# Causal grouped-query attention followed by shared and top-2 routed experts

A Trainium2 kernel in raw Bass, and a series of changes to it. Each change is traced through the code, then its result is given.

The attention part handles four batches of 16 steps, one step for each pair of a 128-row query tile and a key head group, and a lookahead list adds projections and transposes for later steps, and the output projection of an earlier tile, as "fills" through two `shared` PSUM banks. PE multiplies and transposes, ACT writes high parts and exponentials, DVE writes low parts, row maxima and statistics, and Pool raises to the power -0.5 and scales the probabilities. `all_steps` issues the first `PEEL` steps of the first batch as straight code, then runs a `Fori` loop that carries each batch into the next, and ends with the last batch's remaining steps. Counting semaphores such as `s_fill`, `s_drain`, `s_hi`, `s_rms` and `s_rstd` order the engines, with the expected values computed by `count`. A second part loads the stored rows, routes them to experts and adds the results by indirect DMA.

## The inputs

The reference program's inputs, by name, type and shape:

~~~text
L0_attn_x: float32 [4, 512, 256]
L0_attn_Wq: float32 [256, 2048]
L0_attn_Wk: float32 [256, 512]
L0_attn_Wv: float32 [256, 512]
L0_attn_Wo: float32 [2048, 256]
L0_attn_gq: float32 [128]
L0_attn_gk: float32 [128]
L0_ffn_w_router: float32 [8, 256]
L0_ffn_wg: float32 [8, 640, 256]
L0_ffn_wu: float32 [8, 640, 256]
L0_ffn_wd: float32 [8, 256, 640]
L0_ffn_sg: float32 [2, 640, 256]
L0_ffn_su: float32 [2, 640, 256]
L0_ffn_sd: float32 [2, 256, 640]
~~~

## The kernel

This version passes the check below. Parts that the changes do not touch are left out, as marked.

~~~python
import concourse.bass as bass
from concourse import mybir
from contextlib import ExitStack
from math import sqrt
F32 = mybir.dt.float32
F32R = mybir.dt.float32r
ALU = mybir.AluOpType
ACT = mybir.ActivationFunctionType
AX = mybir.AxisListType
P = 128
BATCH, SEQ, HID = 4, 512, 256
HEADS, KV, D = 16, 4, 128
GROUP = HEADS // KV
QT = SEQ // P
KT = HID // P
TILES = BATCH * QT
GW = GROUP * D
STEPS = QT * KV
LAG = 2
RAW = 6
NEG = -1.0e30
def lookahead(i, g):
    if g == 0:
        return ([("V", i, 0)] if i else []) + [("Q", i, 2), ("QT", i, 1)]
    if g == 1:
        return [("XT", i + 1, 0), ("Q", i, 3), ("QT", i, 2)]
    if g == 2:
        return [("WO", i - 1, 0)] + ([] if i else [("V", i, 0)]) + [("K", i + 1, 0), ("Q", i + 1, 0), ("QT", i, 3)]
    return [("KT", i + 1, 0), ("Q", i + 1, 1), ("QT", i + 1, 0)]
FIRST_FILLS = [("XT", 0, 0), ("K", 0, 0), ("Q", 0, 0), ("KT", 0, 0), ("Q", 0, 1), ("QT", 0, 0)]
NFIRST = len(FIRST_FILLS)
HIGH_FILLS = ("XT", "V", "QT", "KT")
def fills_before(u, kinds=("XT", "V", "QT", "KT", "K", "Q", "WO")):
    return sum(kind in kinds for v in range(u) for kind, _, _ in lookahead(v // KV, v % KV))
def flips_before(u):
    return sum(v // KV + 1 for v in range(u))
FILLS, HIGHS, SQUARES, FLIPS = fills_before(STEPS), fills_before(STEPS, HIGH_FILLS), fills_before(STEPS, ("K", "Q")), flips_before(STEPS)
NORMS = 2 * QT
assert FILLS % 2 == 0 and FLIPS % 2 == 0
HIGHS0, SQUARES0, NORMS0 = 3, 3, 1
PEEL = KV
def count(batch, per_batch, within):
    reg, after = batch
    return reg * per_batch + after * per_batch + within
def before_step(batch, u, back):
    reg, after = batch
    if u >= back:
        return batch, u - back
    if isinstance(reg, int) and reg + after == 0:
        return None
    return (reg, after - 1), u - back + STEPS
def all_steps(engine, step):
    for u in range(PEEL):
        step((0, 0), u)
    with engine.Fori(0, BATCH - 1) as b:
        for u in range(PEEL, STEPS):
            step((b, 0), u)
        for u in range(PEEL):
            step((b, 1), u)
    for u in range(PEEL, STEPS):
        step((0, BATCH - 1), u)
def norms_before(u):
    return (u + 1) // 2
def build_attention(nc, x, wq, wk, wv, wo, gq, gk, x_next, x2_dram, x2n_dram, slots_dram, out):
    ctx = ExitStack()
    with ctx:
        def sb(name, shape, dt=F32):
            return ctx.enter_context(nc.sbuf_tensor(name, shape, dt))
        def bank(name):
            return ctx.enter_context(nc.psum_tensor(name, [P, 512], F32))
        def sem(name):
            return ctx.enter_context(nc.semaphore(name))
        def f32(ap):
            return ap.bitcast(F32)
        KV_COLS, ALL_COLS = 2 * KV * D, (2 * KV + HEADS) * D
# ... lines 76 to 122 left out
        s_x2n, s_stored = sem("s_x2n"), [sem("s_stored0"), sem("s_stored1")]
        CREDIT = 4
        def probs_of(u, h):
            n_keys = (u // KV + 1) * P
            return probs[:, (u - 1) % (LAG + 1), h, 0:n_keys] if u else probs_first[:, h, :]
        block = ctx.enter_context(nc.Block())
        PIECES, POOL_PIECES = 10, 6
        def piece_parts(n):
            if n < 6:
                k, c = n % 2, n // 2 * 1024
                return w_hi[:, k, c:c + 1024], w_lo[:, k, c:c + 1024]
            h = (n - 6) * 4
            return (wo_hi[:, h:h + 4, :].rearrange("p h n -> p (h n)"),
                    wo_lo[:, h:h + 4, :].rearrange("p h n -> p (h n)"))
        @block.sync
        def _(sp):
            for free in s_stored:
                sp.sem_inc(free, 32)
            for i in range(QT):
                sp.dma_start(x_tok[:, i, :], x[i * P:(i + 1) * P, :]).then_inc(s_x[i], 16)
                if i == 0:
                    sp.dma_start(gains[:, 0:1], gq).then_inc(s_gain, 16)
                    sp.dma_start(gains[:, 1:2], gk).then_inc(s_gain, 16)
            for n in range(PIECES):
                if n >= RAW:
                    sp.wait_ge(s_w_lo, n - RAW + 1)
                slot = raw[:, n % RAW, :]
                if n < 2:
                    rows = slice(n * P, (n + 1) * P)
                    sp.dma_start(slot[:, 0:512], wk[rows, :]).then_inc(s_raw[n % RAW], 16)
                    sp.dma_start(slot[:, 512:1024], wv[rows, :]).then_inc(s_raw[n % RAW], 16)
                elif n < 6:
                    k, c = n % 2, (n // 2 - 1) * 1024
                    sp.dma_start(slot, wq[k * P:(k + 1) * P, c:c + 1024]).then_inc(s_raw[n % RAW], 32)
                else:
                    h = (n - 6) * 4
                    sp.dma_start(slot.rearrange("p (h n) -> p h n", h=4),
                                 wo[h * P:(h + 4) * P, :].rearrange("(h p) n -> p h n", p=P)
                                 ).then_inc(s_raw[n % RAW], 32)
            sp.wait_ge(s_const, 8)
            for a in range(BT):
                sp.dma_start(slots_dram.rearrange("(t a p) n -> a p t n", p=P, a=BT)[a],
                             empty[:, a, :].unsqueeze(1).to_broadcast([P, BLOCKS, WIDE])).then_inc(s_zero, 16)
            sp.dma_start(out[TILES * P:, :].rearrange("(t p) n -> p t n", p=P), empty[:, :, 0:HID]
                         ).then_inc(s_zero, 16)
            with sp.Fori(0, BATCH) as b:
                for i in range(QT):
                    sp.wait_ge(s_x2n, b * QT + i + 1)
                    sp.dma_start(x2_dram[bass.ds(b * SEQ + i * P, P), :], x2[:, i % 2, :]).then_inc(s_stored[i % 2], 16)
                    sp.dma_start(x2n_dram[bass.ds(b * SEQ + i * P, P), :],
                                 x2n[:, i % 2, :]).then_inc(s_stored[i % 2], 16)
                    nxt = x_next[bass.ds(b * SEQ + i * P, P), :]
                    sp.dma_start(x_tok[:, i, :], nxt).then_inc(s_x[i], 16)
            for stored in s_stored:
                sp.wait_ge(stored, 32 + TILES // 2 * 32)
            for i in range(QT):
                sp.wait_ge(s_x[i], (BATCH + 1) * 16)
            sp.wait_ge(s_zero, 3 * 16)
        @block.gpsimd
        def _(pool):
            pool.memset(ident[:, :], 0.0).then_inc(s_const, 1)
            pool.memset(mask[:, :], 0.0).then_inc(s_const, 1)
            pool.memset(power[:, :], -0.5).then_inc(s_const, 1)
            pool.memset(empty[:, :, 0:WIDE - 1], 0.0).then_inc(s_const, 1)
            for a in range(BT):
                pool.iota(empty[:, a, WIDE - 1:WIDE].bitcast(mybir.dt.int32), pattern=[[0, 1]],
                          base=TILES * P + a * P, channel_multiplier=1).then_inc(s_const, 1)
            pool.wait_ge(s_const, 6)
            pool.affine_select(out=ident[:, :], in_=ident[:, :], compare_op=ALU.not_equal, fill=1.0,
                               base=0, pattern=[[-1, P]], channel_multiplier=1).then_inc(s_const, 1)
            diagonal = mask[:, SEQ - P:SEQ]
            pool.affine_select(out=diagonal, in_=diagonal, compare_op=ALU.is_ge, fill=NEG,
                               base=0, pattern=[[-1, P]], channel_multiplier=1).then_inc(s_const, 1)
            def layernorm_scale(n):
                pool.wait_ge(s_eps, n)
                pool.tensor_tensor(rstd[:, 0:1], mv_eps[:, 0:1], power[:, 0:1], ALU.pow).then_inc(s_rstd, 1)
            def rms_scale(slot, n):
                pool.wait_ge(s_rms_eps, n)
                pool.tensor_tensor(rq[:, slot, :], ssq_eps[:, :], power[:, :], ALU.pow).then_inc(s_rms, 1)
            layernorm_scale(1)
            rms_scale(KV, 1)
            rms_scale(0, 2)
            rms_scale(1, 3)
            for n in range(POOL_PIECES, PIECES):
                pool.wait_ge(s_w_hi, n + 1)
                high, lo_ = piece_parts(n)
                pool.tensor_tensor(lo_, raw[:, n % RAW, :], f32(high), ALU.subtract).then_inc(s_wo_lo, 1)
            with pool.Fori(0, BATCH) as b:
                def small_scales(u):
                    i, g = u // KV, u % KV
                    squares_now = b * SQUARES + SQUARES0 + fills_before(u, ("K", "Q"))
                    if g % 2 == 0:
                        layernorm_scale(b * NORMS + NORMS0 + norms_before(u) + 1)
                    if g == 2:
                        rms_scale(KV, squares_now + 1)
                    rms_scale((g + 2) % KV, squares_now + 1 + (g == 2))
                for u in range(STEPS):
                    if u:
                        small_scales(u - 1)
                    for h in range(GROUP):
                        if h % 2 == 0:
                            pool.wait_ge(s_rinv, b * 2 * STEPS + 2 * u + h // 2 + 1)
                        row = probs_of(u, h)
                        scale = rinv[:, u, h:h + 1].to_broadcast([P, (u // KV + 1) * P])
                        pool.tensor_tensor(row, row, scale, ALU.mult).then_inc(s_probs, 1)
                small_scales(STEPS - 1)
            layernorm_scale(BATCH * NORMS + NORMS0 + 1)
        @block.scalar
        def _(act):
            def split_weights(n):
                act.wait_ge(s_raw[n % RAW], 32 * (n // RAW + 1))
                nc.scalar.activation(piece_parts(n)[0], raw[:, n % RAW, :], ACT.Copy).then_inc(s_w_hi, 1)
            def fill(kind, i, g, n, parity):
                src = shared[parity]
                act.wait_ge(s_fill, n + 1)
                if kind == "XT":
                    nc.scalar.activation(xnT_hi[:, i % 2, :], src[:, 0:HID], ACT.Copy).then_inc(s_hi, 1)
                elif kind == "V":
                    nc.scalar.activation(v_hi[:, i, :], src[:, :], ACT.Copy).then_inc(s_hi, 1)
                elif kind == "QT":
                    nc.scalar.activation(qT_hi[:, g % 2, :], src[:, :], ACT.Copy).then_inc(s_hi, 1)
                elif kind == "KT":
                    s = i % QT * P
                    nc.scalar.activation(kT_hi[:, :, s:s + P], src[:, :].rearrange("p (g k) -> p g k", g=KV),
                                         ACT.Copy, scale=gscale[:, 0:1]).then_inc(s_hi, 1)
            def square(kind, g, n, squared, parity):
                tok = k_tok[:, :] if kind == "K" else q_tok[:, g % 2, :]
                act.wait_ge(s_drain, n + 1)
                if not isinstance(squared, int) or squared >= 2:
                    act.wait_ge(s_ssq, squared - 1)
                nc.scalar.activation(squares[:, parity, :], tok, ACT.Square).then_inc(s_sq, 1)
            for n in range(4):
                split_weights(n)
            act.wait_ge(s_gscale, 1)
            squared = 0
            for n, (kind, i, g) in enumerate(FIRST_FILLS):
                if kind in HIGH_FILLS:
                    fill(kind, i, g, n, n % 2)
                else:
                    square(kind, g, n, squared, squared % 2)
                    squared += 1
                if n == 2:
                    split_weights(4)
                if n == 4:
                    split_weights(5)
            for n in range(POOL_PIECES, PIECES):
                split_weights(n)
            def exps(batch, u, pair):
                act.wait_ge(s_nbias, count(batch, 2 * STEPS, 2 * u + pair + 1))
                for h in (2 * pair, 2 * pair + 1):
                    row = probs_of(u, h)
                    nc.scalar.activation(row, row, ACT.Exp, bias=nbias[:, u, h:h + 1],
                                         scale=rq[:, u % KV, h:h + 1],
                                         accum_out=rowsum[:, u, h:h + 1]).then_inc(s_exp, 1)
            def flip_hi(batch, u, j):
                t = flips_before(u) + j
                act.wait_ge(s_flip, count(batch, FLIPS, t + 1))
                nc.scalar.activation(pT_hi[:, j, :], flip[t % 2][:, :], ACT.Copy).then_inc(s_pT_hi, 1)
            def mixed_hi(batch, u):
                act.wait_ge(s_mixed, count(batch, STEPS, u + 1))
                g = u % KV
                nc.scalar.activation(oT_hi[:, g * GW:(g + 1) * GW], mixed[:, :], ACT.Copy).then_inc(s_oT_hi, 1)
            def step(batch, u):
                mixing = before_step(batch, u, LAG)
                keys = mixing[1] // KV + 1 if mixing else 0
                exps(batch, u, 0)
                for j in range(min(2, keys)):
                    flip_hi(*mixing, j)
                todo = lookahead(u // KV, u % KV)
                if todo[0][0] not in HIGH_FILLS:
                    exps(batch, u, 1)
                for m, (kind, i, g) in enumerate(todo):
                    n = NFIRST + fills_before(u) + m
                    if kind in HIGH_FILLS:
                        fill(kind, i, g, count(batch, FILLS, n), n % 2)
                    if m == 0 and kind in HIGH_FILLS:
                        exps(batch, u, 1)
                for j in range(2, keys):
                    flip_hi(*mixing, j)
                squared = SQUARES0 + fills_before(u, ("K", "Q"))
                for m, (kind, i, g) in enumerate(todo):
                    if kind in ("K", "Q"):
                        square(kind, g, count(batch, FILLS, NFIRST + fills_before(u) + m),
                               count(batch, SQUARES, squared), squared % 2)
                        squared += 1
                if mixing:
                    mixed_hi(*mixing)
# ... lines 310 to 315 left out
        def _(dve):
            holds = [0]
            def hold():
                nc.vector.memset(junk[0:1, holds[0] % 96:holds[0] % 96 + 1], 0.0)
                holds[0] += 1
            def low(out_, src, high, sem_):
                nc.vector.tensor_tensor(out_, src, f32(high), ALU.subtract).then_inc(sem_, 1)
            def split_weights(n):
                dve.wait_ge(s_w_hi, n + 1)
                high, lo_ = piece_parts(n)
                low(lo_, raw[:, n % RAW, :], high, s_w_lo)
            def layernorm_stats(src, n):
                nc.vector.bn_stats(stats[:, :], src).then_inc(s_bn, 1)
                dve.wait_ge(s_bn, n)
                hold()
                nc.vector.bn_aggr(mv[:, 0:2], stats[:, :]).then_inc(s_var, 1)
                dve.wait_ge(s_var, n)
                nc.vector.tensor_scalar(mv_eps[:, 0:1], mv[:, 1:2], 1e-5, None, ALU.add).then_inc(s_eps, 1)
            def layernorm_apply(out_, src, n, sem_):
                dve.wait_ge(s_rstd, n)
                nc.vector.tensor_scalar(out_, src, mv[:, 0:1], rstd[:, 0:1],
                                        ALU.subtract, ALU.mult).then_inc(sem_, 1)
            def sum_squares(slot, parity, n):
                dve.wait_ge(s_sq, n)
                nc.vector.tensor_reduce(ssq[:, slot, :],
                                        squares[:, parity, :].rearrange("p (h d) -> p h d", d=D),
                                        AX.X, ALU.add).then_inc(s_ssq, 1)
                dve.wait_ge(s_ssq, n)
                if not isinstance(n, int) or n > 1:
                    dve.wait_ge(s_rms, n - 1)
                nc.vector.tensor_scalar(ssq_eps[:, :], ssq[:, slot, :], 1.0 / D, 1e-6,
                                        ALU.mult, ALU.add).then_inc(s_rms_eps, 1)
            def normalise_keys(n_stat, n):
                dve.wait_ge(s_rms, n_stat)
                nc.vector.tensor_tensor(kn[:, :].rearrange("p (g d) -> p g d", d=D),
                                        k_tok[:, :].rearrange("p (g d) -> p g d", d=D),
                                        rq[:, KV, :].unsqueeze(2).to_broadcast([P, KV, D]),
                                        ALU.mult).then_inc(s_kn, 1)
            def fill(kind, i, g, n, parity, hi):
                src = shared[parity]
                if kind in ("K", "Q"):
                    dve.wait_ge(s_fill, n + 1)
                    tok = k_tok[:, :] if kind == "K" else q_tok[:, g % 2, :]
                    nc.vector.tensor_copy(tok, src[:, :]).then_inc(s_drain, 1)
                    return
                dve.wait_ge(s_hi, hi)
                if kind == "XT":
                    low(xnT_lo[:, i % 2, :], src[:, 0:HID], xnT_hi[:, i % 2, :], s_drain)
                elif kind == "V":
                    low(v_lo[:, i, :], src[:, :], v_hi[:, i, :], s_drain)
                elif kind == "QT":
                    low(qT_lo[:, g % 2, :], src[:, :], qT_hi[:, g % 2, :], s_drain)
                elif kind == "KT":
                    s = i % QT * P
                    nc.vector.scalar_tensor_tensor(
                        out=kT_lo[:, :, s:s + P], in0=src[:, :].rearrange("p (g k) -> p g k", g=KV),
                        scalar=gscale[:, 0:1], in1=f32(kT_hi[:, :, s:s + P]),
                        op0=ALU.mult, op1=ALU.subtract).then_inc(s_drain, 1)
            for s_ring in (s_max, s_pT, s_oT):
                dve.sem_inc(s_ring, CREDIT)
# ... lines 376 to 386 left out
            for n, (kind, i, g) in enumerate(FIRST_FILLS):
                highs += kind in HIGH_FILLS
                fill(kind, i, g, n, n % 2, highs)
                if kind in ("K", "Q"):
                    squared += 1
                    sum_squares(KV if kind == "K" else g, (squared - 1) % 2, squared)
                    if kind == "K":
                        normalise_keys(1, 1)
                if n == 2:
                    split_weights(4)
                if n == 4:
                    split_weights(5)
            dve.wait_ge(s_wo_lo, PIECES - POOL_PIECES)
            def row_max(batch, u, h):
                n_keys, p = (u // KV + 1) * P, u * GROUP + h
                dve.wait_ge(s_scores, count(batch, GROUP * STEPS, p + 1))
                hold()
                nc.vector.tensor_tensor_reduce(
                    out=probs_of(u, h), in0=scores[p % 3][:, 0:n_keys],
                    in1=mask[:, SEQ - n_keys:SEQ], scale=1.0, scalar=-3.0e38, op0=ALU.add, op1=ALU.max,
                    accum_out=rowmax[:, u, h:h + 1]).then_inc(s_max, 1)
            def exp_bias(batch, u, pair):
                cols = slice(2 * pair, 2 * pair + 2)
                dve.wait_ge(s_max, count(batch, GROUP * STEPS, CREDIT + u * GROUP + 2 * pair + 2))
                if pair == 0:
                    dve.wait_ge(s_rms, count(batch, SQUARES, 2 + u + u // KV))
                nc.vector.scalar_tensor_tensor(
                    out=nbias[:, u, cols], in0=rowmax[:, u, cols], scalar=-1.0,
                    in1=rq[:, u % KV, cols], op0=ALU.mult, op1=ALU.mult).then_inc(s_nbias, 1)
            def row_inverse(batch, u, pair):
                cols = slice(2 * pair, 2 * pair + 2)
                dve.wait_ge(s_exp, count(batch, GROUP * STEPS, u * GROUP + 2 * pair + 2))
                nc.vector.reciprocal(rinv[:, u, cols], rowsum[:, u, cols]).then_inc(s_rinv, 1)
            def flip_low(batch, u, j):
                t = flips_before(u) + j
                dve.wait_ge(s_pT_hi, count(batch, FLIPS, t + 1))
                low(pT_lo[:, j, :], flip[t % 2][:, :], pT_hi[:, j, :], s_pT)
            def mixed_low(batch, u):
                g = u % KV
                dve.wait_ge(s_oT_hi, count(batch, STEPS, u + 1))
                low(oT_lo[:, g * GW:(g + 1) * GW], mixed[:, :], oT_hi[:, g * GW:(g + 1) * GW], s_oT)
            def residual(batch, i, n, parity, norm):
                dve.wait_ge(s_fill, n + 1)
                dve.wait_ge(s_zero, 3 * 16)
                dve.wait_ge(s_stored[i % 2], count(batch, QT * 16, (i // 2 + 1) * 32))
                nc.vector.tensor_tensor(x2[:, i % 2, :], shared[parity][:, 0:HID], x_tok[:, i, :],
                                        ALU.add).then_inc(s_drain, 1)
                dve.wait_ge(s_drain, n + 1)
                hold()
                layernorm_stats(x2[:, i % 2, :], norm)
            def step(batch, u):
                i, g = u // KV, u % KV
                mixing, mixed_ = before_step(batch, u, LAG), before_step(batch, u, LAG + 1)
                keys = mixing[1] // KV + 1 if mixing else 0
                finished = before_step(batch, u, KV)
                norm = NORMS0 + norms_before(u)
                row_max(batch, u, 0)
                row_max(batch, u, 1)
                exp_bias(batch, u, 0)
                if mixed_:
                    mixed_low(*mixed_)
                row_max(batch, u, 2)
                row_max(batch, u, 3)
                exp_bias(batch, u, 1)
                if g == 1:
                    layernorm_apply(xn[:, :], x_tok[:, (i + 1) % QT, :], count(batch, NORMS, norm), s_xn)
                if g == 3:
                    if finished:
                        layernorm_apply(x2n[:, (i - 1) % 2, :], x2[:, (i - 1) % 2, :],
                                        count(batch, NORMS, norm), s_x2n)
                    else:
                        dve.wait_ge(s_rstd, norm)
                    normalise_keys(count(batch, SQUARES, SQUARES0 + fills_before(u, ("K", "Q"))),
                                   count(batch, QT, i + 2))
                row_inverse(batch, u, 0)
                for j in range(min(2, keys)):
                    flip_low(*mixing, j)
                sums, highs = [], HIGHS0 + fills_before(u, HIGH_FILLS)
                squared = SQUARES0 + fills_before(u, ("K", "Q"))
                for m, (kind, ti, tg) in enumerate(lookahead(i, g)):
                    n = NFIRST + fills_before(u) + m
                    at = count(batch, FILLS, n)
                    if kind == "WO" and finished:
                        residual(finished[0], ti % QT, at, n % 2, count(batch, NORMS, norm + 1))
                    elif kind == "WO":
                        dve.wait_ge(s_drain, at)
                        for counted in (s_drain, s_bn, s_var, s_eps):
                            dve.sem_inc(counted, 1)
                    else:
                        highs += kind in HIGH_FILLS
                        fill(kind, ti, tg, at, n % 2, count(batch, HIGHS, highs))
                    if m == 0:
                        row_inverse(batch, u, 1)
                    if kind in ("K", "Q"):
                        squared += 1
                        sums.append((KV if kind == "K" else tg, (squared - 1) % 2, count(batch, SQUARES, squared)))
                for j in range(2, keys):
                    flip_low(*mixing, j)
                for slot, parity, at in sums:
                    sum_squares(slot, parity, at)
                if g == 0:
                    nx = (i + 1) % QT
                    dve.wait_ge(s_x[nx], count(batch, 16, 16 + (16 if i + 1 == QT else 0)))
                    hold()
                    layernorm_stats(x_tok[:, nx, :], count(batch, NORMS, norm + 1))
            all_steps(dve, step)
            final = (0, BATCH - 1)
            mixed_low(final, STEPS - LAG - 1)
            for u in range(STEPS - LAG, STEPS):
                for j in range(QT):
                    flip_low(final, u, j)
                mixed_low(final, u)
            norm = BATCH * NORMS + NORMS0 + 1
            residual(final, QT - 1, NFIRST + BATCH * FILLS, NFIRST % 2, norm)
            layernorm_apply(x2n[:, (QT - 1) % 2, :], x2[:, (QT - 1) % 2, :], norm, s_x2n)
        @block.tensor
        def _(pe):
# ... lines 504 to 510 left out
                                   w_hi[:, k, c:c + 512], w_lo[:, k, c:c + 512], k == 0, k == KT - 1)
                return last
            def turn(out_, src, tiles):
                for j in range(tiles):
                    last = nc.tensor.transpose(out_[:, j * P:(j + 1) * P], src[:, j * P:(j + 1) * P], ident[:, :])
                return last
            def fill(kind, i, g, parity, tile, xt_drained):
                to = shared[parity][:, :]
                if kind == "XT":
                    pe.wait_ge(s_xn, tile)
                    last = turn(to, xn, KT)
                elif kind == "K":
                    pe.wait_ge(s_drain, xt_drained)
                    last = project(to, i % 2, 0)
                elif kind == "V":
                    last = project(to, i % 2, KV * D)
                elif kind == "Q":
                    last = project(to, i % 2, KV_COLS + g * GW)
                elif kind == "KT":
                    pe.wait_ge(s_kn, tile)
                    last = turn(to, kn, KV)
                elif kind == "QT":
                    last = turn(to, q_tok[:, g % 2, :], GROUP)
                last.then_inc(s_fill, 1)
            pe.wait_ge(s_const, 8)
            for n, (kind, i, g) in enumerate(FIRST_FILLS):
                if n >= 2:
                    pe.wait_ge(s_drain, n - 1)
                if kind == "K":
                    pe.wait_ge(s_w_lo, 2)
                if kind == "Q":
                    pe.wait_ge(s_w_lo, 4)
                fill(kind, i, g, n % 2, 1, 1)
            pe.wait_ge(s_w_lo, POOL_PIECES)
            def scores_of(batch, u, h):
                g = u % KV
                n_keys, p = (u // KV + 1) * P, u * GROUP + h
                to = scores[p % 3][:, 0:n_keys]
                if h == 0:
                    pe.wait_ge(s_drain, count(batch, FILLS, NFIRST + fills_before(u)))
                user = p - 3 if p >= 3 else {0: -1, 1: -3, 2: -2}[p]
                pe.wait_ge(s_max, count(batch, GROUP * STEPS, CREDIT + user + 1))
                cols = slice(h * P, (h + 1) * P)
                product(to, qT_hi[:, g % 2, cols], qT_lo[:, g % 2, cols],
                        kT_hi[:, g, 0:n_keys], kT_lo[:, g, 0:n_keys], True, True).then_inc(s_scores, 1)
            def flip_tile(batch, u, j):
                t = flips_before(u) + j
                if j == 0:
                    pe.wait_ge(s_probs, count(batch, GROUP * STEPS, (u + 1) * GROUP))
                pe.wait_ge(s_pT, count(batch, FLIPS, CREDIT + t - 1))
                for h in range(GROUP):
                    last = nc.tensor.transpose(flip[t % 2][:, h * P:(h + 1) * P],
                                               probs_of(u, h)[:, j * P:(j + 1) * P], ident[:, :])
                last.then_inc(s_flip, 1)
            def mix(batch, u, j):
                i, g = u // KV, u % KV
                if j == 0:
                    pe.wait_ge(s_oT, count(batch, STEPS, CREDIT + u))
                pe.wait_ge(s_pT, count(batch, FLIPS, CREDIT + flips_before(u) + j + 1))
                cols = slice(g * D, (g + 1) * D)
# ... lines 571 to 574 left out
            def attend(batch, u):
                for j in range(u // KV + 1):
                    if j + 2 <= u // KV:
                        flip_tile(batch, u, j + 2)
                    mix(batch, u, j)
            def project_out(batch, i, n, parity):
                pe.wait_ge(s_drain, n - 1)
                pe.wait_ge(s_oT, count(batch, STEPS, CREDIT + (i + 1) * KV))
                for h in range(HEADS):
                    rows = slice(h * P, (h + 1) * P)
                    last = product(shared[parity][:, 0:HID], oT_hi[:, rows], oT_lo[:, rows],
                                   wo_hi[:, h, :], wo_lo[:, h, :], h == 0, h == HEADS - 1)
                last.then_inc(s_fill, 1)
            def step(batch, u):
                i, g = u // KV, u % KV
                mixing, finished = before_step(batch, u, LAG), before_step(batch, u, KV)
                for h in range(GROUP):
                    scores_of(batch, u, h)
                if mixing:
                    for j in range(min(2, mixing[1] // KV + 1)):
                        flip_tile(*mixing, j)
                for m, (kind, ti, tg) in enumerate(lookahead(i, g)):
                    n = NFIRST + fills_before(u) + m
                    at = count(batch, FILLS, n)
                    if kind == "WO" and finished:
                        project_out(finished[0], ti % QT, at, n % 2)
                    elif kind == "WO":
                        pe.wait_ge(s_fill, at)
                        pe.sem_inc(s_fill, 1)
                    else:
                        pe.wait_ge(s_drain, count(batch, FILLS, n - 1))
                        fill(kind, ti, tg, n % 2, count(batch, QT, ti + 1),
                             count(batch, FILLS, n - 2))
                if mixing:
                    attend(*mixing)
            all_steps(pe, step)
            final = (0, BATCH - 1)
            for u in range(STEPS - LAG, STEPS):
                flip_tile(final, u, 0)
                flip_tile(final, u, 1)
                attend(final, u)
            project_out(final, QT - 1, NFIRST + BATCH * FILLS, NFIRST % 2)
EXPERTS, INNER = 8, 640
IT = INNER // P
BT = 2
ROWS = BT * P
PAIRS = [(0, 2), (2, 2), (4, 1)]
PAIR_AT = [0, 2 * KT * 2 * P, 2 * KT * 4 * P]
DOWN_AT = 2 * KT * INNER
WCOLS = DOWN_AT + IT * HID
LAST_AT = WCOLS - HID
PIECE_AT = PAIR_AT + [DOWN_AT, LAST_AT, WCOLS]
PIECES_E = len(PIECE_AT) - 1
META = EXPERTS + 1
WIDE = HID + META
SHARED, SHARED_BLOCKS = 2, BATCH * SEQ // ROWS
TOP = 2
BLOCKS = TOP * BATCH * SEQ // ROWS + EXPERTS - 1
SECOND, ROUTED = SHARED_BLOCKS, SHARED * SHARED_BLOCKS
END = ROUTED + BLOCKS
# ... lines 635 to 646 left out
def build_experts(nc, packed, wr, out, x2_dram, x2n_dram, slots_dram):
    ctx = ExitStack()
    with ctx:
        def sb(name, shape, dt=F32):
            return ctx.enter_context(nc.sbuf_tensor(name, shape, dt))
        def bank(name):
            return ctx.enter_context(nc.psum_tensor(name, [P, 512], F32))
        def sem(name):
            return ctx.enter_context(nc.semaphore(name))
        def f32(ap):
            return ap.bitcast(F32)
# ... lines 658 to 671 left out
        TE = [P, TILES, EXPERTS]
# ... lines 673 to 691 left out
        QUARTERS, QTILES = 4, TILES // 4
# ... lines 693 to 698 left out
        NTE = TILES * EXPERTS
# ... lines 700 to 719 left out
        NP = len(PAIRS)
        LAST = PIECES_E - 1
# ... lines 722 to 745 left out
        def _(sp):
            def tiled(rows):
                return rows.rearrange("(a p) n -> p a n", p=P)
            sp.dma_start(wr_sb[:, :, :], wr.rearrange("(k p) e -> p k e", p=P)).then_inc(s_wr, 16)
# ... lines 750 to 762 left out
            load_rows(0, 0)
            sp.dma_start(resident[:, 0, :], packed[EXPERTS]).then_inc(s_raw[0], 16)
            sp.dma_start(resident[:, 1, :], packed[EXPERTS + 1]).then_inc(s_raw[1], 16)
            load_residual(0, 0)
            sp.wait_ge(s_turned, 1)
# ... lines 768 to 806 left out
        def _(pool):
            pool.memset(eye[:, :], 0.0).then_inc(s_const, 1)
            pool.memset(ones[:, :], 1.0).then_inc(s_const, 1)
            pool.memset(lower[:, :, :], 1.0).then_inc(s_const, 1)
            pool.iota(rank_i[:, :], pattern=[[-1, EXPERTS]], base=EXPERTS, channel_multiplier=0
                      ).then_inc(s_const, 1)
            pool.iota(edge_i[:, :], pattern=[[ROWS, EXPERTS]], base=0, channel_multiplier=0).then_inc(s_const, 1)
            pool.iota(block_i[:, :], pattern=[[1, BLOCKS]], base=0, channel_multiplier=0).then_inc(s_const, 1)
            pool.iota(token_i[:, :], pattern=[[P, TILES]], base=0, channel_multiplier=1).then_inc(s_const, 1)
            pool.wait_ge(s_const, 7)
            pool.affine_select(out=eye[:, :], in_=eye[:, :], compare_op=ALU.not_equal, fill=1.0,
                               base=0, pattern=[[-1, P]], channel_multiplier=1).then_inc(s_const, 1)
            pool.affine_select(out=before[:, :], in_=ones[:, :], compare_op=ALU.is_gt, fill=0.0,
                               base=0, pattern=[[1, P]], channel_multiplier=-1).then_inc(s_const, 1)
            pool.affine_select(out=lower[:, :, :], in_=lower[:, :, :], compare_op=ALU.is_gt, fill=0.0,
                               base=0, pattern=[[1, EXPERTS], [-1, EXPERTS]], channel_multiplier=0
                               ).then_inc(s_const, 1)
            pool.wait_ge(s_slot, 1)
            for t in range(TILES):
                for c in range(TOP):
                    pool.indirect_dma_start(
                        out=slots_dram, out_offset=bass.IndirectOffsetOnAxis(ap=slot[:, c, t:t + 1], axis=0),
                        in_=x_all[:, t, :], in_offset=None).then_inc(s_scat, 16)
            with pool.Fori(0, BLOCKS) as at:
                pool.wait_ge(s_meta, 16 * at + 16)
                pool.wait_ge(s_y, at * BT + ROUTED * BT + RING2 + BT)
                pool.sem_inc(s_may_add, 1)
                for a in range(BT):
                    pool.indirect_dma_start(
                        out=out, out_offset=bass.IndirectOffsetOnAxis(
                            ap=meta[:, a, EXPERTS:META].bitcast(mybir.dt.int32), axis=0),
                        in_=y[:, a, :], in_offset=None, compute_op=ALU.add).then_inc(s_added, 16)
        @block.scalar
        def _(act):
            def high(out_, src, s):
                nc.scalar.activation(out_, src, ACT.Copy).then_inc(s, 1)
            def copy_logits(q):
                act.wait_ge(s_by_expert, q + 1)
                if q >= 2:
                    act.wait_ge(s_logits, q - 1)
                high(logits_sb[0:EXPERTS, q % 2 * 512:(q % 2 + 1) * 512], by_expert[q % 2][0:EXPERTS, :], s_copied)
            act.wait_ge(s_wr, 16)
            high(wr_hi[:, :, :], wr_sb[:, :, :], s_wr_hi)
            for q in range(QUARTERS):
                act.wait_ge(s_quarter, q + 1)
                if q >= 2:
                    act.wait_ge(s_by_expert, q - 1)
                for k in range(KT):
                    high(quarter_hi[q % 2][:, k * 512:(k + 1) * 512], turned_x[q % 2][k][:, :], s_quarter_hi)
# ... lines 856 to 858 left out
            def turn_high(n, parity):
                act.wait_ge(s_turned, n + 1)
                high(xT_hi[:, parity, :, :], xt[:, :].rearrange("p (k r) -> p k r", k=KT), s_xT_hi)
            def silu(n, pair):
                act.wait_ge(s_gu, n * NP + pair + 1)
                act.wait_ge(s_h, n * NP + pair + 1)
                nc.scalar.activation(h_cols(h, pair), gu_banks(pair)[0], ACT.Silu).then_inc(s_silu, 1)
            def h_high(n, pair):
                act.wait_ge(s_mul, n * NP + pair + 1 + RING3)
                high(h_cols(h_hi, pair), h_cols(h, pair), s_h_hi)
            def piece_high(expert, p):
# ... lines 870 to 872 left out
            turn_high(0, 0)
            act.wait_ge(s_raw[0], 16)
            piece_high(0, 0)
            act.wait_ge(s_held, 1)
            nc.scalar.activation(score[:, :, :], tmp[:, :, :], ACT.Exp, scale=-1.0).then_inc(s_neg, 1)
            for piece in range(1, LAST):
# ... lines 879 to 881 left out
            def work(n, parity, fresh, swap, more=True):
# ... lines 883 to 886 left out
                if fresh is not None:
                    if not isinstance(n, int) or n:
                        act.wait_ge(s_dn, n)
                    piece_high(fresh, LAST)
                if more:
# ... lines 892 to 896 left out
                if swap is not None:
                    piece_high(swap, 2)
                    act.wait_ge(s_dn_most, n + 1)
                    piece_high(swap, 3)
                if more:
                    silu(n + 1, 0)
                    h_high(n + 1, 0)
            def expert_of(at):
                return act.value_load(owner[0:1, bass.ds(at, 1)], min_val=0, max_val=EXPERTS - 1)
            for kind, first in ((0, 0), (1, SECOND)):
# ... lines 907 to 910 left out
                if kind == 0:
                    act.wait_ge(s_raw[1], 16)
                    nxt = 1
                else:
                    act.wait_ge(s_owner, 1)
                    act.wait_ge(s_resident, EXPERTS * 16)
                    nxt = expert_of(0)
                work(first + SHARED_BLOCKS - 1, 1, None, nxt)
# ... lines 919 to 923 left out
        def _(dve):
            steps = [0]
            def step(ins):
                steps[0] += 1
                ins.then_inc(s_rt, 1)
                dve.wait_ge(s_rt, steps[0])
            def low(out_, src, hi, s):
                nc.vector.tensor_tensor(out_, src, f32(hi), ALU.subtract).then_inc(s, 1)
            dve.sem_inc(s_mul, RING3)
            dve.sem_inc(s_h, RING3)
# ... lines 934 to 959 left out
            def piece_low(expert, p, n):
                dve.wait_ge(s_w_hi, n)
                cols = slice(PIECE_AT[p], PIECE_AT[p + 1])
                low(w_lo[:, cols], resident[:, bass.ds(expert, 1), cols].rearrange("p a c -> p (a c)"),
                    w_hi[:, cols], s_w)
# ... lines 965 to 1014 left out
            EE = [P, EXPERTS, EXPERTS]
# ... lines 1016 to 1036 left out
            def block_owners():
                TB = [P, BLOCKS, EXPERTS]
# ... lines 1039 to 1158 left out
            def turn(n):
                pe.wait_ge(s_xb, n * 16 + 16)
                if not isinstance(n, int) or n:
                    pe.wait_ge(s_xT, n)
                for k in range(KT):
                    for a in range(BT):
                        last = nc.tensor.transpose(xt[:, k * ROWS + a * P:k * ROWS + (a + 1) * P],
                                                   xb[:, a, k * P:(k + 1) * P], eye[:, :])
                last.then_inc(s_turned, 1)
# ... lines 1168 to 1239 left out
def kernel(**inputs):
# ... lines 1241 to 1248 left out
    def given(name, array):
        arrays[name] = _np.ascontiguousarray(array)
        return nc.dram_tensor(name, arrays[name].shape, f32, kind="ExternalInput").ap()
    def scratch(name, rows, columns=HID):
        return nc.dram_tensor(name, (rows, columns), f32).ap()
# ... lines 1254 to 1261 left out
    out = nc.dram_tensor("out", (tokens + ROWS, HID), f32, kind="ExternalOutput").ap()
# ... lines 1263 to 1268 left out
~~~

## The check

Each version is built for the chip and then run in the instruction-level simulator with its race detector on. The run must end, and the outputs must be finite and agree with the reference within bounds. A version can fail by a data race (a PSUM bank conflict among them), a semaphore race, a deadlock, NaN or inf, wrong values, a read of memory that it has not written, or a refusal by the build. The simulator fills memory that was never written with NaN and refuses most reads of bytes that still belong to an earlier tile.

## Change 1, to the kernel above

~~~diff
--- before.py
+++ after.py
@@ -454,8 +454,6 @@
                     if finished:
                         layernorm_apply(x2n[:, (i - 1) % 2, :], x2[:, (i - 1) % 2, :],
                                         count(batch, NORMS, norm), s_x2n)
-                    else:
-                        dve.wait_ge(s_rstd, norm)
                     normalise_keys(count(batch, SQUARES, SQUARES0 + fills_before(u, ("K", "Q"))),
                                    count(batch, QT, i + 2))
                 row_inverse(batch, u, 0)
~~~

The change removes the `s_rstd` wait that DVE makes in the first batch at `g == 3`, when there is no finished tile to normalise. Two things are to be checked: whether Pool's `layernorm_scale` for the skipped tile is done with `mv_eps` and `rstd` before DVE next writes `mv_eps`, and whether the `s_rms` count awaited in `normalise_keys` is reached only after that scale.

In step 2 of the first batch the `WO` entry has no finished tile, so DVE runs `dve.sem_inc(counted, 1)` and `s_eps` goes from 2 to 3. Pool answers in `small_scales(2)` with the third `layernorm_scale`, which reads `mv_eps[:, 0:1]` and rewrites `rstd`. DVE's next write of `mv_eps` is in `layernorm_stats` at the end of step 4. Before that, in step 3, `normalise_keys` waits for `s_rms` at `SQUARES0 + fills_before(u, ("K", "Q"))`, which is 3 + 4 = 7.

`s_rms` rises once per `rms_scale`. Counts 1 to 3 precede Pool's loop, `small_scales(0)` and `small_scales(1)` give 4 and 5, and `small_scales(2)` gives 6 and 7, both behind its `layernorm_scale`. The "GPSIMD Engine Reference" page of the Trainium skill says that a core finishes its share of one instruction before the next, and that completion needs all eight cores.

A count of 7 therefore means that the third scale has read `mv_eps` and written `rstd`. The next reader of `rstd`, step 5, waits for `s_rstd` at 4.

Verdict: it passes the check.

Result: the version passed the check.

## Change 2, to the kernel above

~~~diff
--- before.py
+++ after.py
@@ -42,6 +42,9 @@
 def count(batch, per_batch, within):
     reg, after = batch
     return reg * per_batch + after * per_batch + within
+def is_first(batch):
+    reg, after = batch
+    return isinstance(reg, int) and reg + after == 0
 def before_step(batch, u, back):
     reg, after = batch
     if u >= back:
@@ -126,7 +129,10 @@
             n_keys = (u // KV + 1) * P
             return probs[:, (u - 1) % (LAG + 1), h, 0:n_keys] if u else probs_first[:, h, :]
         block = ctx.enter_context(nc.Block())
-        PIECES, POOL_PIECES = 10, 6
+        PIECES, POOL_PIECES = 10, (6, 7)
+        DVE_PIECES = PIECES - len(POOL_PIECES)
+        def raw_slot(n):
+            return n if n < RAW else n - PIECES + RAW
         def piece_parts(n):
             if n < 6:
                 k, c = n % 2, n // 2 * 1024
@@ -145,20 +151,20 @@
                     sp.dma_start(gains[:, 1:2], gk).then_inc(s_gain, 16)
             for n in range(PIECES):
                 if n >= RAW:
-                    sp.wait_ge(s_w_lo, n - RAW + 1)
-                slot = raw[:, n % RAW, :]
+                    sp.wait_ge(s_w_lo, raw_slot(n) + 1)
+                slot = raw[:, raw_slot(n), :]
                 if n < 2:
                     rows = slice(n * P, (n + 1) * P)
-                    sp.dma_start(slot[:, 0:512], wk[rows, :]).then_inc(s_raw[n % RAW], 16)
-                    sp.dma_start(slot[:, 512:1024], wv[rows, :]).then_inc(s_raw[n % RAW], 16)
+                    sp.dma_start(slot[:, 0:512], wk[rows, :]).then_inc(s_raw[raw_slot(n)], 16)
+                    sp.dma_start(slot[:, 512:1024], wv[rows, :]).then_inc(s_raw[raw_slot(n)], 16)
                 elif n < 6:
                     k, c = n % 2, (n // 2 - 1) * 1024
-                    sp.dma_start(slot, wq[k * P:(k + 1) * P, c:c + 1024]).then_inc(s_raw[n % RAW], 32)
+                    sp.dma_start(slot, wq[k * P:(k + 1) * P, c:c + 1024]).then_inc(s_raw[raw_slot(n)], 32)
                 else:
                     h = (n - 6) * 4
                     sp.dma_start(slot.rearrange("p (h n) -> p h n", h=4),
                                  wo[h * P:(h + 4) * P, :].rearrange("(h p) n -> p h n", p=P)
-                                 ).then_inc(s_raw[n % RAW], 32)
+                                 ).then_inc(s_raw[raw_slot(n)], 32)
             sp.wait_ge(s_const, 8)
             for a in range(BT):
                 sp.dma_start(slots_dram.rearrange("(t a p) n -> a p t n", p=P, a=BT)[a],
@@ -201,12 +207,11 @@
                 pool.tensor_tensor(rq[:, slot, :], ssq_eps[:, :], power[:, :], ALU.pow).then_inc(s_rms, 1)
             layernorm_scale(1)
             rms_scale(KV, 1)
-            rms_scale(0, 2)
-            rms_scale(1, 3)
-            for n in range(POOL_PIECES, PIECES):
+            for n, statistics in zip(POOL_PIECES, (2, 3)):
                 pool.wait_ge(s_w_hi, n + 1)
                 high, lo_ = piece_parts(n)
-                pool.tensor_tensor(lo_, raw[:, n % RAW, :], f32(high), ALU.subtract).then_inc(s_wo_lo, 1)
+                pool.tensor_tensor(lo_, raw[:, raw_slot(n), :], f32(high), ALU.subtract).then_inc(s_wo_lo, 1)
+                rms_scale(statistics - 2, statistics)
             with pool.Fori(0, BATCH) as b:
                 def small_scales(u):
                     i, g = u // KV, u % KV
@@ -230,8 +235,8 @@
         @block.scalar
         def _(act):
             def split_weights(n):
-                act.wait_ge(s_raw[n % RAW], 32 * (n // RAW + 1))
-                nc.scalar.activation(piece_parts(n)[0], raw[:, n % RAW, :], ACT.Copy).then_inc(s_w_hi, 1)
+                act.wait_ge(s_raw[raw_slot(n)], 32 * (n // RAW + 1))
+                nc.scalar.activation(piece_parts(n)[0], raw[:, raw_slot(n), :], ACT.Copy).then_inc(s_w_hi, 1)
             def fill(kind, i, g, n, parity):
                 src = shared[parity]
                 act.wait_ge(s_fill, n + 1)
@@ -261,12 +266,8 @@
                 else:
                     square(kind, g, n, squared, squared % 2)
                     squared += 1
-                if n == 2:
-                    split_weights(4)
-                if n == 4:
-                    split_weights(5)
-            for n in range(POOL_PIECES, PIECES):
-                split_weights(n)
+                for piece in ((4, 5), (6, 7), (8,), (9,), (), ())[n]:
+                    split_weights(piece)
             def exps(batch, u, pair):
                 act.wait_ge(s_nbias, count(batch, 2 * STEPS, 2 * u + pair + 1))
                 for h in (2 * pair, 2 * pair + 1):
@@ -323,7 +324,7 @@
             def split_weights(n):
                 dve.wait_ge(s_w_hi, n + 1)
                 high, lo_ = piece_parts(n)
-                low(lo_, raw[:, n % RAW, :], high, s_w_lo)
+                low(lo_, raw[:, raw_slot(n), :], high, s_w_lo)
             def layernorm_stats(src, n):
                 nc.vector.bn_stats(stats[:, :], src).then_inc(s_bn, 1)
                 dve.wait_ge(s_bn, n)
@@ -392,11 +393,9 @@
                     sum_squares(KV if kind == "K" else g, (squared - 1) % 2, squared)
                     if kind == "K":
                         normalise_keys(1, 1)
-                if n == 2:
+                if n == 0:
                     split_weights(4)
-                if n == 4:
                     split_weights(5)
-            dve.wait_ge(s_wo_lo, PIECES - POOL_PIECES)
             def row_max(batch, u, h):
                 n_keys, p = (u // KV + 1) * P, u * GROUP + h
                 dve.wait_ge(s_scores, count(batch, GROUP * STEPS, p + 1))
@@ -489,6 +488,10 @@
                     dve.wait_ge(s_x[nx], count(batch, 16, 16 + (16 if i + 1 == QT else 0)))
                     hold()
                     layernorm_stats(x_tok[:, nx, :], count(batch, NORMS, norm + 1))
+                if is_first(batch) and u < 2:
+                    split_weights(8 + u)
+                if is_first(batch) and u == 1:
+                    dve.wait_ge(s_wo_lo, len(POOL_PIECES))
             all_steps(dve, step)
             final = (0, BATCH - 1)
             mixed_low(final, STEPS - LAG - 1)
@@ -541,7 +544,7 @@
                 if kind == "Q":
                     pe.wait_ge(s_w_lo, 4)
                 fill(kind, i, g, n % 2, 1, 1)
-            pe.wait_ge(s_w_lo, POOL_PIECES)
+            pe.wait_ge(s_w_lo, RAW)
             def scores_of(batch, u, h):
                 g = u % KV
                 n_keys, p = (u // KV + 1) * P, u * GROUP + h
@@ -607,6 +610,9 @@
                              count(batch, FILLS, n - 2))
                 if mixing:
                     attend(*mixing)
+                if is_first(batch) and u == PEEL - 1:
+                    pe.wait_ge(s_w_lo, DVE_PIECES)
+                    pe.wait_ge(s_wo_lo, len(POOL_PIECES))
             all_steps(pe, step)
             final = (0, BATCH - 1)
             for u in range(STEPS - LAG, STEPS):
~~~

The change remaps `raw` slots, gives Pool pieces 6 and 7 and DVE pieces 8 and 9, and moves the later splits among the first fills and steps. Two things are to be checked: whether each slot of `raw` is read for the last time before anything else writes its bytes, and whether `wo_hi` and `wo_lo` are complete before the first `project_out` reads them.

Pieces 0 to 5 keep their own slots, and pieces 6, 7, 8 and 9 get slots 2, 3, 4 and 5. Their loads wait for `s_w_lo` at `raw_slot(n) + 1`, so 3, 4, 5 and 6. That count is DVE's `low` of the slot's first piece, which had itself waited on `s_w_hi` for ACT's read. ACT then awaits 64 on the slot's `s_raw`, both loads of 32. Pool reads slots 2 and 3, DVE reads 4 and 5 at the ends of steps 0 and 1, and `dve.wait_ge(s_wo_lo, len(POOL_PIECES))` closes step 1. Even a `probs` laid over `raw` in order is written late enough: step 0 uses `probs_first`, and `row_max` would reach slots 0–1, 2–3 and 4–5 in steps 1, 2 and 3.

The first `project_out` runs in step 6. At the end of step 3 PE awaits `s_w_lo` at 8 (pieces 0–5, 8, 9) and `s_wo_lo` at 2 (pieces 6, 7). Each low part follows `s_w_hi` at n + 1, and ACT splits in piece order, so all 16 heads are complete. ACT's last loads need `s_w_lo` at 6, given at first fill 0.

Verdict: it passes the check.

Result: the version passed the check.

## Change 3, on top of change 1

~~~diff
--- before.py
+++ after.py
@@ -38,7 +38,7 @@
 NORMS = 2 * QT
 assert FILLS % 2 == 0 and FLIPS % 2 == 0
 HIGHS0, SQUARES0, NORMS0 = 3, 3, 1
-PEEL = KV
+PEEL = LAG + 1
 def count(batch, per_batch, within):
     reg, after = batch
     return reg * per_batch + after * per_batch + within
~~~

The change lowers `PEEL` from four steps to three, so that step 3 of the first batch is issued inside the `Fori` body. Two things are to be checked: whether the `mixing` and `mixed_` look-backs give None wherever the first batch has no earlier step, and whether step 3 writes `x2n` and increments `s_x2n` only for a tile that has been finished.

With `PEEL` at 3, steps 0 to 2 of the first batch are issued as `step((0, 0), u)`, and the integer `reg` lets `before_step` return None there. `mixing` looks back `LAG` = 2 and `mixed_` looks back 3. Step 3 satisfies `u >= back` for both and gets steps 1 and 0 of its own batch, so these look-backs hold.

`finished` looks back `KV` = 4. Step 3 is now issued as `step((b, 0), u)` with a register: 3 is below 4, `isinstance(reg, int)` is false, and the result is `(b, -1)` with step 15, which is true even when b is 0. DVE therefore runs `layernorm_apply` on `x2[:, (i - 1) % 2, :]`, slot 1. The peeled step 2 had skipped `residual` and only raised semaphores, so `s_rstd` does reach 3 and nothing stops the read. `residual` first fills slot 0 in step 6 and slot 1 in step 10.

The instruction's completion then makes `s_x2n` 1, and the sync queue stores `x2[:, 0, :]` and `x2n[:, 0, :]`, which `residual` and `layernorm_apply` fill only in steps 6 and 7. The store of `x2n[:, 0, :]` reads a row buffer that has not been fully written yet; DVE's instruction comes first because it releases that store.

Verdict: it reads memory that it has not written, or goes out of bounds.

Result: the version read memory that it had not written, or went out of bounds.

~~~text
RuntimeError: Attempt to read data for sbuf tensor rows_out (id: 30) accessed memory that's partially uninitialized
~~~
